# A change to a kernel

A Trainium2 kernel in raw Bass. Each change is traced through the code before it is run; then its result is given, and at the end why.

## The inputs

From the reference program:

~~~python
kernel_name = 'mk_audio_tower_d1_tok_audfeat768_r4_e9f6dd'
~~~

The reference program's inputs, by name, type and shape:

~~~text
x: float32 [8, 1024, 192]
L0_tok_w: float32 [192, 1]
L0_tok_b: float32 [1]
L0_attn_Wq: float32 [4, 192, 192]
L0_attn_bq: float32 [4, 192]
L0_attn_Wk: float32 [4, 192, 192]
L0_attn_bk: float32 [4, 192]
L0_attn_Wv: float32 [4, 192, 192]
L0_attn_bv: float32 [4, 192]
L0_attn_Wc: float32 [4, 192, 192]
L0_attn_bc: float32 [4, 192]
L0_attn_Wo: float32 [4, 192, 192]
L0_attn_bo: float32 [4, 192]
L0_attn_g1: float32 [4, 192]
L0_attn_b1: float32 [4, 192]
L0_attn_Wi: float32 [4, 192, 768]
L0_attn_bi: float32 [4, 768]
L0_attn_Wo2: float32 [4, 768, 192]
L0_attn_bo2: float32 [4, 192]
L0_attn_g2: float32 [4, 192]
L0_attn_b2: float32 [4, 192]
L0_ffn_enc_w: float32 [192, 64]
L0_ffn_enc_b: float32 [64]
L0_ffn_sw_w: float32 [64, 8]
L0_ffn_sw_b: float32 [8]
L0_ffn_w1: float32 [8, 192, 64]
L0_ffn_b1: float32 [8, 64]
L0_ffn_w2: float32 [8, 64, 192]
L0_ffn_b2: float32 [8, 192]
~~~

## The kernel

This version passes the check below. Parts that the changes do not touch are left out, as marked.

~~~python
from contextlib import ExitStack
import concourse.bass as bass
from concourse import mybir
ALU = mybir.AluOpType
ACT = mybir.ActivationFunctionType
F32 = mybir.dt.float32
BF16 = mybir.dt.bfloat16
I32 = mybir.dt.int32
AX = mybir.AxisListType
B, N, D = 8, 1024, 192
KEEP = int(round(N * 0.7))
L, H, DH = 4, 12, 16
F = 768
R, E = 64, 8
LN_EPS, BLOCK_EPS = 1e-5, 1e-12
T = 6
P = 120
S = T * P
HALF = S // 2
MT = 2
# ... lines 21 to 26 stand in the diff
SLOTS = STEPS + B + 1
Q_PARTS = (0, 0, 0, 1, 1, 2)
K_PARTS = (0, 1, 2, 0, 1, 0)
# ... lines 30 to 36 stand in the diff
def kept(t):
    return P if t < FULL else LAST
class Tally:
    def __init__(self, sem, before=0):
        self.sem, self.before, self.count = sem, before, 0
    def add(self, instruction, by=1):
        instruction.then_inc(self.sem, by)
        self.count += by
# ... lines 45 to 62 stand in the diff
    link(nc.vector.tensor_tensor(spread[:], stats[:, :, 1], stats[:, :, 4], ALU.subtract))
# ... lines 64 to 70 left out
def sort_tokens(nc, x, tok_w, tok_b, scores_d, sorted_d, state_d):
    with ExitStack() as ctx:
        sb = lambda name, shape, dt=F32: ctx.enter_context(nc.sbuf_tensor("so_" + name, shape, dt))
# ... lines 74 to 82 left out
        before = sb("before", [128, 128])
# ... lines 84 to 107 left out
        moments = sem("moments")
# ... lines 109 to 167 left out
        def _(dve):
# ... lines 169 to 205 left out
            for b in range(B):
# ... lines 207 to 211 left out
                combine_stats(nc, dve, done, stats, mean_var, mean_gap, D).then_inc(moments, 1)
                dve.wait_ge(moments, b + 1)
                dve.wait_ge(rstd_ready, b + 1)
                for t in range(T):
                    xt = kept_x[:, b, t * D:(t + 1) * D]
# ... lines 217 to 237 stand in the diff
        sem = lambda name: ctx.enter_context(nc.semaphore("la_" + name))
        q_stack = sb("q_stack", [ROWS, H, S], BF16)
        k_stack = sb("k_stack", [ROWS, H, S], BF16)
# ... lines 241 to 244 left out
        resid = sb("resid", [P, T, D])
        x1 = sb("x1", [P, T, D])
        xT = sb("xT", [DM, MT, S])
        featT = sb("featT", [DM, MT, S])
        ctxt = sb("ctx", [P, T, D])
# ... lines 250 to 253 left out
        v_aug = sb("v_aug", [P, T, H, 32])
        o_sb = sb("o_sb", [128, HALF])
# ... lines 256 to 265 left out
        ident = sb("ident", [128, 128])
# ... lines 267 to 275 stand in the diff
        mean_gap = sb("mean_gap", [P, T])
        eps = sb("eps", [P, T])
# ... lines 278 to 285 stand in the diff
        ffn_loaded = sem("ffn_loaded")
        qk_loaded = sem("qk_loaded")
        c_loaded = sem("c_loaded")
        m_loaded = sem("m_loaded")
# ... lines 290 to 294 left out
        o_copied = sem("o_copied")
        bank_full = sem("bank_full")
        bank_free = sem("bank_free")
# ... lines 298 to 300 left out
        max_ready = sem("max_ready")
        moments1 = sem("moments1")
        moments2 = sem("moments2")
# ... lines 304 to 308 left out
        resid_mid = sem("resid_mid")
# ... lines 310 to 321 left out
        def job_base(n):
            return n * STEP_JOBS + PRO_JOBS
        @block.sync
        def _(sp):
# ... lines 326 to 351 left out
            def store_parts(operand, count):
                sp.wait_ge(parts_ready, count)
# ... lines 354 to 356 left out
            def load_stack(stack, operand, order, loaded):
# ... lines 358 to 363 stand in the diff
            store_parts(1, 2)
# ... lines 365 to 368 left out
            with sp.Fori(0, STEPS) as n:
                sp.wait_ge(pv_done, n * STEP_TILES + TILE_CREDIT)
                sp.wait_ge(parts_stored, 16 * 9 * (n + 1))
                load_stack(q_stack, 0, Q_PARTS, qk_loaded)
                load_stack(k_stack, 2, K_PARTS, qk_loaded)
# ... lines 374 to 392 stand in the diff
            sp.dma_start(state_d[STEPS - 1].rearrange("(p t) d -> p t d", t=T), x1[:]).then_inc(x_stored, 16)
            sp.wait_ge(x_stored, 16 * (STEPS + 1) + 1)
            sp.wait_ge(parts_stored, 16 * 9 * (STEPS + 1))
            sp.wait_ge(c_loaded, 16 * 12 * (STEPS + 1))
            sp.wait_ge(proj_loaded, 16 * N_PROJ * (STEPS + 1))
        @block.tensor
        def _(pe):
            def mm(out, a, b, start=True, stop=True):
# ... lines 401 to 407 stand in the diff
                    for half in range(2):
                        bank = take(ring)
                        for t in range(3):
                            last = nc.tensor.transpose(job_ps[0:DM, bank, t * P:(t + 1) * P],
                                                       src[:, half * 3 + t, m * DM:(m + 1) * DM], ident[0:P, 0:P])
                        last.then_inc(bank_full, 1)
# ... lines 414 to 428 left out
            def scores(kind, tile, unit, gh, kt, pair):
                g, half = divmod(gh, 2)
                pe.wait_ge(exp_done, unit - 1 + UNIT_CREDIT)
                ks, qs, rows = (d_stack, c_stack, KQ) if kind == COS else (k_stack, q_stack, ROWS)
                for j in (2 * pair, 2 * pair + 1):
                    h = g * GH + j
                    diagonal = kind == COS and kt // 3 == half
                    last = mm(score_ps[0:P, j, 0:HALF], ks[0:rows, h, kt * P:(kt + 1) * P],
                              qs[0:rows, h, half * HALF:(half + 1) * HALF], True, not diagonal)
                    if diagonal:
                        at = (kt % 3) * P
                        last = mm(score_ps[0:P, j, at:at + P], ident16[0:P, 0:P], minus_ident[0:P, 0:P], False, True)
                last.then_inc(scores_ready, 1)
            def values(tile, span, gh, kt):
# ... lines 443 to 452 stand in the diff
                bank = take(ring)
                pe.wait_ge(o_copied, copies)
                for t in range(3):
                    last = nc.tensor.transpose(job_ps[0:P, bank, t * 128:(t + 1) * 128], o_sb[:, t * P:(t + 1) * P], ident[:])
                last.then_inc(bank_full, 1)
            def max_tile(ring, i):
                if i is None:
                    return
                h, qt, half = i // (2 * T), (i // 2) % T, i % 2
                bank = take(ring)
                if half == 0:
                    out, keys = job_ps[0:P, bank, 0:HALF], k_stack[0:KQ, h, 0:HALF]
                else:
# ... lines 466 to 480 stand in the diff
                    if i == 0:
                        pe.wait_ge(bank_free, ring.before + ring.count - 1 + BANK_CREDIT)
                    for t in (2 * i, 2 * i + 1):
                        for k in range(MT):
                            last = mm(job_ps[0:P, bank, (t % 2) * D:(t % 2 + 1) * D], featT[:, k, t * P:(t + 1) * P],
                                      wo[:, k, :], k == 0, k == 1)
                    last.then_inc(bank_full, 1)
            def mlp_in(ring, i):
# ... lines 489 to 492 left out
                for k in range(MT):
                    last = mm(job_ps[:, bank, 0:HALF], wi[:, k, m * 128:(m + 1) * 128],
                              featT[:, k, half * HALF:(half + 1) * HALF], k == 0, k == 1)
                last.then_inc(bank_full, 1)
            def mlp_out(ring, i, n):
                pe.wait_ge(gelu_done, n + 1)
                bank = take(ring)
                for t in (2 * i, 2 * i + 1):
                    for k in range(FM):
# ... lines 502 to 508 stand in the diff
            project_cv(ring, 0)
# ... lines 510 to 512 left out
            turn_features(ring, c_tok)
# ... lines 514 to 553 stand in the diff
                                    turn_features(ring, ctxt)
                                if gh == 0 and kt == 5:
                                    pe.wait_ge(ffn_loaded, 16 * N_FFN * (n + 1))
# ... lines 557 to 564 stand in the diff
                            else:
# ... lines 566 to 568 left out
                                    project_t(ring, wq, kt - 2)
# ... lines 570 to 582 stand in the diff
            output_projection(ring)
            pe.wait_ge(normed1, T * (STEPS + 1))
# ... lines 585 to 590 left out
        def _(act):
# ... lines 592 to 598 stand in the diff
                            tile = n * STEP_TILES + (kind * SPANS + gh) * T + kt
                            unit = n * STEP_UNITS + ((kind * SPANS + gh) * T + kt) * 2
                            for pair in range(2):
                                act.wait_ge(scores_ready, unit + pair + 1)
                                if pair == 0:
                                    act.wait_ge(pv_done, tile - 2 + TILE_CREDIT)
                                nc.scalar.activation(prob[:, kt % 3, 2 * pair:2 * pair + 2, :],
                                                     score_ps[0:P, 2 * pair:2 * pair + 2, 0:HALF], ACT.Exp,
                                                     scale=-1.0 if kind == COS else 1.0).then_inc(exp_done, 1)
# ... lines 608 to 610 left out
        def _(dve):
            def full(ring):
                bank, use = ring.take()
                dve.wait_ge(bank_full, use)
                return bank
# ... lines 616 to 655 left out
            def unit_c(count):
                dve.wait_ge(c_norm_ready, count)
                view = c_tok[:, :, :].rearrange("p t (h d) -> p (t h) d", d=DH)
                nc.vector.tensor_tensor(view, view, c_norm[:, :, None].broadcast_to([P, T * H, DH]),
                                        ALU.mult).then_inc(c_unit, 1)
            def place_v(count):
                dve.wait_ge(pv_done, count)
                nc.vector.tensor_copy(v_aug[:, :, :, 0:DH].rearrange("p t h d -> p (t h) d"),
# ... lines 664 to 670 stand in the diff
                sums = job_ps[0:P, bank, 0:3 * 128].rearrange("p (t j c) -> p t j c", t=3, j=GH)
# ... lines 672 to 675 left out
                nc.vector.tensor_tensor(out, sums[:, :, :, 0:DH], recip[:, :, :, None].broadcast_to([P, 3, GH, DH]),
                                        ALU.mult).then_inc(bank_free, 1)
# ... lines 678 to 689 stand in the diff
                dve.wait_ge(vec, done.now())
                combine_stats(nc, dve, done, stats, mean_var, mean_gap, D).then_inc(moments, 1)
            def norm_rows(moments, rstd_ready, normed, n):
                dve.wait_ge(moments, n + 1)
# ... lines 694 to 697 left out
            def take_max(ring, i):
                if i is None:
# ... lines 700 to 710 stand in the diff
                    dve.wait_ge(vec, done.now())
                    done.add(nc.vector.tensor_copy(max_part[:, 0:T, i, :], view(0)))
                    dve.wait_ge(vec, done.now())
# ... lines 714 to 724 stand in the diff
                nc.vector.tensor_scalar(hid[:, m, half * HALF:(half + 1) * HALF], job_ps[:, bank, 0:HALF],
                                        bi_col[:, m:m + 1], None, ALU.add).then_inc(bank_free, 1)
            done = Tally(vec)
            done.add(nc.vector.memset(v_aug[:], 0.0))
# ... lines 729 to 735 stand in the diff
            nc.vector.memset(max_part[:], 0.0).then_inc(x_stored, 1)
# ... lines 737 to 743 stand in the diff
            for m in range(MT):
# ... lines 745 to 753 left out
            split(16 * 6, ring.count + BANK_CREDIT)
# ... lines 755 to 779 stand in the diff
                            if kind == COS:
                                if gh == 0 and kt == 3:
                                    dve.wait_ge(ctx_ready, SPANS * n + 1)
                                    copy_turned(ring, featT)
# ... lines 784 to 802 stand in the diff
# ... lines 803 to 806 left out
                                if gh == 2 and kt == 1:
                                    dve.wait_ge(parts_ready, 3 * n + 4)
# ... lines 809 to 815 stand in the diff
                                        split(16 * (9 * n + 15), ring.before + ring.count + BANK_CREDIT)
# ... lines 817 to 836 stand in the diff
            order = Tally(pool)
            def after(instruction):
                gp.wait_ge(pool, order.add(instruction))
# ... lines 840 to 843 left out
            def root(moments, ready, n):
                gp.wait_ge(moments, n + 1)
# ... lines 846 to 879 left out
            order = Tally(pool, start + 5 * STEPS)
# ... lines 881 to 883 left out
            root(moments2, rstd2, STEPS)
            result(STEPS)
# ... lines 886 to 892 stand in the diff
        sem = lambda name: ctx.enter_context(nc.semaphore("ex_" + name))
# ... lines 894 to 909 left out
        total = sb("total", [P, T])
        prob = sb("prob", [P, T, E])
        prob_max = sb("prob_max", [P, T])
        first = sb("first", [P, E])
# ... lines 914 to 921 left out
# ... lines 922 to 928 stand in the diff
        bank_full = sem("bank_full")
        bank_free = sem("bank_free")
        vec = sem("vec")
        moments = sem("moments")
# ... lines 933 to 943 left out
        def _(sp):
# ... lines 945 to 953 left out
            for k in range(MT):
# ... lines 955 to 966 stand in the diff
# ... lines 967 to 969 left out
        def _(gp):
            nc.gpsimd.memset(ident[:], 0.0).then_inc(pool, 1)
            nc.gpsimd.memset(spread[:], 1.0).then_inc(pool, 1)
            for e in range(E):
                nc.gpsimd.memset(first[:, e:e + 1], float(E - e)).then_inc(consts, 1)
# ... lines 975 to 984 left out
            with gp.Fori(0, B) as b:
                gp.wait_ge(moments, b + 1)
# ... lines 987 to 990 left out
        def _(pe):
            def mm(out_, a, b_, start=True, stop=True):
                return nc.tensor.matmul(out_, a, b_, start=start, stop=stop)
# ... lines 994 to 1006 stand in the diff
                        bank = take()
                        for t in range(3):
                            last = nc.tensor.transpose(job_ps[0:DM, bank, t * P:(t + 1) * P],
                                                       y[:, half * 3 + t, m * DM:(m + 1) * DM], ident[0:P, 0:P])
                        last.then_inc(bank_full, 1)
# ... lines 1012 to 1045 left out
                for i in range(3):
                    bank = take()
                    for t in (2 * i, 2 * i + 1):
# ... lines 1049 to 1051 left out
                        last = mm(to, onehotT[:, t * P:(t + 1) * P], b2[:], False, True)
                    last.then_inc(bank_full, 1)
                assert ring.count == EX_JOBS
        @block.scalar
        def _(act):
# ... lines 1057 to 1074 stand in the diff
                def full():
                    bank, use = ring.take()
                    dve.wait_ge(bank_full, use)
                    return bank
# ... lines 1079 to 1091 left out
                for m in range(MT):
                    for half in range(2):
                        bank = full()
                        nc.vector.tensor_copy(yT[:, m, half * HALF:(half + 1) * HALF],
                                              job_ps[0:DM, bank, 0:HALF]).then_inc(bank_free, 1)
                for half in range(2):
                    bank = full()
                    nc.vector.tensor_scalar(encT[:, half * HALF:(half + 1) * HALF], job_ps[0:R, bank, 0:HALF],
                                            enc_b[:, 0:1], None, ALU.add).then_inc(bank_free, 1)
# ... lines 1101 to 1107 stand in the diff
                    for half in range(2):
                        bank = full()
# ... lines 1110 to 1125 left out
                for c in range(EC):
                    for half in range(2):
                        bank = full()
                        part = hid[:, c, half * HALF:(half + 1) * HALF]
                        nc.vector.tensor_tensor(part, part, job_ps[:, bank, 0:HALF], ALU.mult).then_inc(bank_free, 1)
                dve.wait_ge(out_stored, 32 * b + 1)
                for i in range(3):
                    bank = full()
                    for t in (2 * i, 2 * i + 1):
# ... lines 1135 to 1137 left out
                        if t % 2:
# ... lines 1139 to 1145 stand in the diff
    sorted_d = nc.dram_tensor("sorted_scratch", (B * N, D), F32, kind="Internal").ap()
    state_d = nc.dram_tensor("state_scratch", (SLOTS, S, D), F32, kind="Internal").ap()
# ... lines 1148 to 1177 left out
~~~

## The check

Each version is built for the chip and then run in the instruction-level simulator with its race detector on. The run must end, and the outputs must be finite and agree with the reference within bounds. A version can fail by a data race, a semaphore race, a deadlock, NaN or inf, wrong values, a read of memory that it has not written, or a refusal by the build. The simulator fills memory that was never written with NaN and refuses most reads of bytes that still belong to an earlier tile. The race detector takes semaphore waits and drains, with what follows from them, as order. Queue order serves between TensorE's matmuls and transposes, except in the row-tile case below; on another engine it does not order a compute instruction's write after an earlier compute instruction's read, whatever the distance. It also counts as data races, when nothing orders them, two engines on one PSUM bank and 32-partition quadrant, reads included; two matmuls from different row tiles of one tiling mode into one bank and quadrant; and two Pool instructions in which different Q7 cores both read or both write the same 16 partitions, the cores being counted from each operand's start partition. A wait on an engine's compute instruction covers its earlier compute instructions. Most reads of SBUF or PSUM bytes last written under another tensor's name are refused, padding included.

## Change 1, to the kernel above

~~~diff
--- before.py
+++ after.py
@@ -21,6 +21,7 @@
 DM = D // MT
 FM = F // 128
 XT = N // 128
+COS, DOT = 0, 1
 GROUPS, GH = 3, 4
 SPANS = GROUPS * 2
 STEPS = L * B
@@ -30,7 +31,7 @@
 KQ = len(Q_PARTS) * DH
 ROWS = KQ + 3
 MAX_TILES = H * T * 2
-MAX_PER_TILE = 5
+GROUP_TILES = GH * T * 2
 HIDDEN_AT = (0, 3, 5)
 LAST = (KEEP - 1) // T
 FULL = KEEP - LAST * T
@@ -45,18 +46,21 @@
         return self.before + self.count
     def now(self):
         return self.before + self.count
-def max_tile_at(gh, kt, i):
-    n = ((gh - 1) * T + kt) * MAX_PER_TILE + i
-    return n if gh and n < MAX_TILES else None
+def max_tile_at(kind, gh, kt, i):
+    if kind == COS:
+        n = ((gh - 2) * T + kt) * 4 + i
+        return n if gh >= 2 and i < 4 else None
+    n = 2 * GROUP_TILES + (gh * T + kt) * 3 + i
+    return n if n < 3 * GROUP_TILES and i < 3 else None
 def hidden_at(gh, kt):
     return ((gh - 2) * len(HIDDEN_AT) + HIDDEN_AT.index(kt)) if gh >= 2 and kt in HIDDEN_AT else None
 class Ring:
-    def __init__(self, before=0):
-        self.before, self.count = before, 0
+    def __init__(self, depth, before=0, bank=0):
+        self.depth, self.before, self.bank, self.count = depth, before, bank, 0
     def take(self):
         k = self.count
         self.count += 1
-        return k % 2, self.before + k + 1
+        return (self.bank + k) % self.depth, self.before + k + 1
 def combine_stats(nc, dve, done, stats, mean_var, spread, width):
     def link(instruction):
         dve.wait_ge(done.sem, done.add(instruction))
@@ -217,21 +221,31 @@
                     nc.vector.tensor_scalar(xt, xt, mean_var[:, t, 0:1], rstd[:, t:t + 1],
                                             ALU.subtract, ALU.mult).then_inc(normed, 1)
                 dve.wait_ge(normed, T * (b + 1))
-COS, DOT = 0, 1
 SPAN_UNITS = T * 2
 STEP_UNITS = 2 * SPANS * SPAN_UNITS
 STEP_TILES = 2 * SPANS * T
 STEP_SPANS = 2 * SPANS
 PRO_JOBS = 4 + T + 4 + 4 + 4
 TAIL_JOBS = 4 + 3 + 4 + FM * 2 + 3
-STEP_JOBS = PRO_JOBS + TAIL_JOBS + STEP_SPANS + MAX_TILES + 2
-COS_JOBS = 4 + 3 + 4 + 2 * FM + SPANS + MAX_TILES
-TURNED_MAX_JOBS = COS_JOBS + 2
-DOT_JOBS = TURNED_MAX_JOBS + 4 + T + 1 + 3
-UNIT_CREDIT, TILE_CREDIT, BANK_CREDIT = 2, 3, 2
-VEC_PRO, VEC_STEP = 18, 57
+STEP_JOBS = PRO_JOBS + TAIL_JOBS + STEP_SPANS + MAX_TILES + GROUPS
+MAX_DONE_AT = ((COS, 4, 0), (DOT, 0, 0), (DOT, 2, 4))
+MAX_TURNED_AT = ((COS, 4, 1), (DOT, 0, 1), (DOT, 2, 5))
+def jobs_at(kind, gh, kt):
+    n = sum(max_tile_at(kind, gh, kt, i) is not None for i in range(4)) + (kt == 2) + ((kind, gh, kt) in MAX_TURNED_AT)
+    if kind == COS:
+        n += {(0, 3): 4, (0, 5): 3, (1, 5): 4}.get((gh, kt), 0) + (hidden_at(gh, kt) is not None)
+    else:
+        n += {(0, 3): 1, (0, 4): 1, (0, 5): 1, (1, 2): 2, (1, 3): 2, (2, 1): 4, (4, 3): 2, (4, 4): 2}.get((gh, kt), 0)
+    return n
+def jobs_through(kind, gh, kt):
+    order = [(s, g, t) for s in (COS, DOT) for g in range(SPANS) for t in range(T)]
+    n = sum(jobs_at(*at) for at in order[:order.index((kind, gh, kt)) + 1])
+    return n + (4 + T if kind == DOT else 0)
+UNIT_CREDIT, TILE_CREDIT, OUT_CREDIT = 2, 3, 1
+BANKS = BANK_CREDIT = 3
+VEC_PRO, VEC_STEP = 18, 67
 N_PROJ, N_FFN = 9, 13
-assert STEP_JOBS % 2 == 0 and PRO_JOBS % 2 == 0
+assert STEP_JOBS % BANKS == 0 and jobs_through(DOT, SPANS - 1, T - 1) == STEP_JOBS
 def layers(nc, w, parts_d, state_d):
     with ExitStack() as ctx:
         sb = lambda name, shape, dt=F32: ctx.enter_context(nc.sbuf_tensor("la_" + name, shape, dt))
@@ -267,9 +281,9 @@
         ident16 = sb("ident16", [128, 128], BF16)
         minus_ident = sb("minus_ident", [128, 128], BF16)
         minus_half = sb("minus_half", [P, T * H])
-        neg_max = sb("neg_max", [P, 2, T * H])
-        max_part = sb("max_part", [P, T + 1, 3, H], BF16)
-        maxT = sb("maxT", [3 * H, S], BF16)
+        neg_max = sb("neg_max", [P, GROUPS, 2, T * GH])
+        max_part = sb("max_part", [P, 2 * T - 1, 3, GH], BF16)
+        maxT = sb("maxT", [3 * GH, GROUPS, S], BF16)
         recip = sb("recip", [P, 3, GH])
         stats = sb("stats", [P, T, 6])
         mean_var = sb("mean_var", [P, T, 2])
@@ -278,8 +292,8 @@
         rstd = sb("rstd", [P, T])
         c_norm = sb("c_norm", [P, T * H])
         score_ps = ctx.enter_context(nc.psum_tensor("la_score", [128, GH, 512], F32))
-        out_ps = ctx.enter_context(nc.psum_tensor("la_out", [128, 2, 512], F32))
-        job_ps = ctx.enter_context(nc.psum_tensor("la_job", [128, 2, 512], F32))
+        out_ps = ctx.enter_context(nc.psum_tensor("la_out", [128, 512], F32))
+        job_ps = ctx.enter_context(nc.psum_tensor("la_job", [128, BANKS, 512], F32))
         job16 = job_ps[:, :, :].bitcast(BF16)
         consts = sem("consts")
         proj_loaded = sem("proj_loaded")
@@ -358,6 +372,11 @@
                 for i, p in enumerate(order):
                     sp.dma_start(stack[i * DH:(i + 1) * DH, :, :],
                                  parts_d[operand, p].rearrange("(h d) s -> d h s", d=DH)).then_inc(loaded, 16)
+            def load_max(n, g):
+                sp.wait_ge(bank_free, job_base(n) + jobs_through(*MAX_TURNED_AT[g]) + BANK_CREDIT)
+                for i in range(3):
+                    sp.dma_start(q_stack[KQ + i:KQ + i + 1, g * GH:(g + 1) * GH, :],
+                                 maxT[i * GH:(i + 1) * GH, g, :]).then_inc(m_loaded, 16)
             load_projection(bass.ds(0, 1), bass.ds(STEPS, 1))
             load_mlp(bass.ds(0, 1), bass.ds(STEPS, 1))
             store_parts(0, 1)
@@ -374,19 +393,19 @@
                 sp.wait_ge(x_stored, 16 * n + 1)
                 sp.wait_ge(bank_free, job_base(n) + BANK_CREDIT)
                 load_projection(bass.ds(((n + 1) // B) % L, 1), bass.ds(slot_of_input(n + 1), 1))
-                sp.wait_ge(bank_free, job_base(n) + TURNED_MAX_JOBS + BANK_CREDIT)
-                for i in range(3):
-                    sp.dma_start(q_stack[KQ + i:KQ + i + 1, :, :], maxT[i * H:(i + 1) * H, :]).then_inc(m_loaded, 16)
+                load_max(n, 0)
+                load_max(n, 1)
                 store_parts(0, 3 * n + 4)
                 store_parts(1, 3 * n + 5)
                 sp.wait_ge(scores_ready, n * STEP_UNITS + STEP_UNITS // 2)
                 sp.wait_ge(parts_stored, 16 * (9 * n + 15))
                 load_stack(c_stack, 1, Q_PARTS, c_loaded)
                 load_stack(d_stack, 1, K_PARTS, c_loaded)
+                load_max(n, 2)
                 sp.wait_ge(x_out, n + 1)
                 sp.dma_start(state_d[bass.ds(slot_of_output(n), 1)].rearrange("a (p t) d -> p (a t) d", t=T),
                              x1[:]).then_inc(x_stored, 16)
-                sp.wait_ge(bank_free, job_base(n) + DOT_JOBS + BANK_CREDIT)
+                sp.wait_ge(bank_free, job_base(n) + jobs_through(DOT, 0, 5) + BANK_CREDIT)
                 load_mlp(bass.ds(n // B, 1), bass.ds(slot_of_input(n), 1))
                 store_parts(2, 3 * n + 6)
             sp.wait_ge(x_out, STEPS + 1)
@@ -401,7 +420,7 @@
                 return nc.tensor.matmul(out, a, b, start=start, stop=stop)
             def take(ring):
                 bank, use = ring.take()
-                pe.wait_ge(bank_free, use - 2 + BANK_CREDIT)
+                pe.wait_ge(bank_free, use)
                 return bank
             def turn_features(ring, src):
                 for m in range(MT):
@@ -443,10 +462,10 @@
                 g = gh // 2
                 pe.wait_ge(exp_done, 2 * tile + 2 + UNIT_CREDIT)
                 if kt == 0:
-                    pe.wait_ge(o_copied, span - 1 + BANK_CREDIT)
+                    pe.wait_ge(o_copied, span + OUT_CREDIT)
                 rows = kept(kt)
                 for j in range(GH):
-                    last = mm(out_ps[32 * j:32 * j + 32, gh % 2, 0:HALF], v_aug[0:rows, kt, g * GH + j, :],
+                    last = mm(out_ps[32 * j:32 * j + 32, 0:HALF], v_aug[0:rows, kt, g * GH + j, :],
                               prob[0:rows, kt % 3, j, :], kt == 0, kt == T - 1)
                 last.then_inc(pv_done, 1)
             def turn_out(ring, copies):
@@ -466,15 +485,14 @@
                     out = job_ps[0:P, bank, 0:3 * LAST]
                     keys = k_stack[0:KQ, h, HALF:S].rearrange("p (t k) -> p t k", t=3)[:, :, 0:LAST]
                 mm(out, q_stack[0:KQ, h, qt * P:(qt + 1) * P], keys).then_inc(bank_full, 1)
-            def turn_max(ring):
-                for half in range(2):
-                    bank = take(ring)
-                    for t in range(3):
-                        q = half * 3 + t
-                        last = nc.tensor.transpose(job16[0:6 * H, bank, t * P:(t + 1) * P],
-                                                   max_part[:, q:q + 2, :, :].rearrange("p t a h -> p (t a h)"),
-                                                   ident16[0:P, 0:P])
-                    last.then_inc(bank_full, 1)
+            def turn_max(ring, count):
+                bank = take(ring)
+                pe.wait_ge(max_ready, count)
+                for t in range(T):
+                    last = nc.tensor.transpose(job16[0:3 * GH * T, bank, t * P:(t + 1) * P],
+                                               max_part[:, t:t + T, :, :].rearrange("p t a h -> p (t a h)"),
+                                               ident16[0:P, 0:P])
+                last.then_inc(bank_full, 1)
             def output_projection(ring):
                 for i in range(3):
                     bank = take(ring)
@@ -502,7 +520,7 @@
                         last = mm(job_ps[0:P, bank, (t % 2) * D:(t % 2 + 1) * D], hid[:, k, t * P:(t + 1) * P],
                                   wo2[:, k, :], k == 0, k == FM - 1)
                 last.then_inc(bank_full, 1)
-            ring = Ring(0)
+            ring = Ring(BANKS)
             pe.wait_ge(consts, 1)
             pe.wait_ge(proj_loaded, 16 * N_PROJ)
             turn_features(ring, x_in)
@@ -514,40 +532,43 @@
             for m in range(MT):
                 project_t(ring, wk, m)
             assert ring.count == PRO_JOBS
+            pe.wait_ge(c_loaded, 16 * 12)
+            for pair in range(2):
+                scores(COS, 0, pair, 0, 0, pair)
             with pe.Fori(0, STEPS) as n:
-                ring = Ring(job_base(n))
+                ring = Ring(BANKS, job_base(n), PRO_JOBS % BANKS)
                 for kind in (COS, DOT):
                     if kind == COS:
-                        pe.wait_ge(c_loaded, 16 * 12 * (n + 1))
                         pe.wait_ge(v_ready, n + 1)
                     else:
-                        pe.wait_ge(max_ready, n + 1)
-                        turn_max(ring)
                         pe.wait_ge(proj_loaded, 16 * N_PROJ * (n + 2))
                         turn_features(ring, x_in)
                         project_cv(ring, n)
-                        pe.wait_ge(m_loaded, 16 * 3 * (n + 1))
                     for gh in range(SPANS):
                         span = n * STEP_SPANS + kind * SPANS + gh
                         for kt in range(T):
                             tile = n * STEP_TILES + (kind * SPANS + gh) * T + kt
                             unit = n * STEP_UNITS + ((kind * SPANS + gh) * T + kt) * 2
-                            if kind == COS and gh == 1 and kt == 0:
+                            if kind == DOT and gh % 2 == 0 and kt == 0:
+                                pe.wait_ge(m_loaded, 16 * 3 * (GROUPS * n + gh // 2 + 1))
+                            if kind == COS and gh == 2 and kt == 0:
                                 pe.wait_ge(qk_loaded, 16 * 12 * (n + 1))
-                            scores(kind, tile, unit, gh, kt, 0)
-                            if kind == COS:
-                                max_tile(ring, max_tile_at(gh, kt, 0))
-                            scores(kind, tile, unit + 1, gh, kt, 1)
-                            if kind == COS:
-                                max_tile(ring, max_tile_at(gh, kt, 1))
+                            first = kind == COS and gh == 0 and kt == 0
+                            if not first:
+                                scores(kind, tile, unit, gh, kt, 0)
+                            max_tile(ring, max_tile_at(kind, gh, kt, 0))
+                            if not first:
+                                scores(kind, tile, unit + 1, gh, kt, 1)
+                            max_tile(ring, max_tile_at(kind, gh, kt, 1))
                             if kt:
                                 values(tile - 1, span, gh, kt - 1)
                             elif gh:
                                 values(tile - 1, span - 1, gh - 1, T - 1)
-                            if kind == COS:
-                                max_tile(ring, max_tile_at(gh, kt, 2))
+                            max_tile(ring, max_tile_at(kind, gh, kt, 2))
+                            if (kind, gh, kt) in MAX_TURNED_AT:
+                                turn_max(ring, GROUPS * n + MAX_TURNED_AT.index((kind, gh, kt)) + 1)
                             if kt == 2:
-                                turn_out(ring, span + BANK_CREDIT)
+                                turn_out(ring, span + OUT_CREDIT)
                             if kind == COS:
                                 if gh == 0 and kt == 3:
                                     pe.wait_ge(ctx_ready, SPANS * n + 1)
@@ -557,8 +578,7 @@
                                     output_projection(ring)
                                 if hidden_at(gh, kt) is not None:
                                     mlp_in(ring, hidden_at(gh, kt))
-                                max_tile(ring, max_tile_at(gh, kt, 3))
-                                max_tile(ring, max_tile_at(gh, kt, 4))
+                                max_tile(ring, max_tile_at(kind, gh, kt, 3))
                                 if gh == 1 and kt == 5:
                                     pe.wait_ge(normed1, T * (n + 1))
                                     turn_features(ring, x1)
@@ -570,13 +590,18 @@
                                 if gh == 2 and kt == 1:
                                     pe.wait_ge(c_unit, n + 2)
                                     turn_features(ring, c_tok)
-                                if gh == 3 and kt in (3, 4):
+                                if gh == 4 and kt in (3, 4):
                                     project_t(ring, wk, kt - 3)
+                            assert ring.count == jobs_through(kind, gh, kt), (kind, gh, kt, ring.count)
+                    if kind == DOT:
+                        pe.wait_ge(c_loaded, 16 * 12 * (n + 2))
+                        for pair in range(2):
+                            scores(COS, 0, (n + 1) * STEP_UNITS + pair, 0, 0, pair)
                     last_tile = n * STEP_TILES + (kind + 1) * SPANS * T - 1
                     values(last_tile, n * STEP_SPANS + (kind + 1) * SPANS - 1, SPANS - 1, T - 1)
                 assert ring.count == STEP_JOBS
-            ring = Ring(job_base(STEPS))
-            turn_out(ring, STEP_SPANS * STEPS + BANK_CREDIT)
+            ring = Ring(BANKS, job_base(STEPS), PRO_JOBS % BANKS)
+            turn_out(ring, STEP_SPANS * STEPS + OUT_CREDIT)
             pe.wait_ge(ctx_ready, SPANS * STEPS + 1)
             turn_features(ring, ctxt)
             pe.wait_ge(ffn_loaded, 16 * N_FFN * (STEPS + 1))
@@ -592,7 +617,7 @@
             with act.Fori(0, STEPS) as n:
                 for kind in (COS, DOT):
                     if kind == DOT:
-                        act.wait_ge(bank_free, job_base(n) + COS_JOBS + BANK_CREDIT)
+                        act.wait_ge(bank_free, job_base(n) + jobs_through(COS, SPANS - 1, T - 1) + BANK_CREDIT)
                         nc.scalar.activation(hid[:], hid[:], ACT.Gelu).then_inc(gelu_done, 1)
                     for gh in range(SPANS):
                         for kt in range(T):
@@ -664,7 +689,7 @@
                                       v_next[:, :, :].rearrange("p t (h d) -> p (t h) d", d=DH)).then_inc(v_ready, 1)
             def copy_out(span, gh):
                 dve.wait_ge(pv_done, (span + 1) * T + TILE_CREDIT)
-                nc.vector.tensor_copy(o_sb[:], out_ps[:, gh % 2, 0:HALF]).then_inc(o_copied, 1)
+                nc.vector.tensor_copy(o_sb[:], out_ps[:, 0:HALF]).then_inc(o_copied, 1)
             def add_out(ring, kind, gh, count):
                 g, half = divmod(gh, 2)
                 bank = full(ring)
@@ -678,12 +703,12 @@
                 dve.wait_ge(bank_free, ring.before + ring.count + BANK_CREDIT)
                 if kind == DOT:
                     nc.vector.tensor_tensor(target, target, partial[:, :, :], ALU.add).then_inc(ctx_ready, 1)
-            def take_rows(ring, moments):
-                for i in range(3):
-                    bank = full(ring)
-                    nc.vector.tensor_tensor(x1[:, 2 * i:2 * i + 2, :],
-                                            job_ps[0:P, bank, 0:2 * D].rearrange("p (t d) -> p t d", t=2),
-                                            resid[:, 2 * i:2 * i + 2, :], ALU.add).then_inc(bank_free, 1)
+            def take_rows(ring, i):
+                bank = full(ring)
+                nc.vector.tensor_tensor(x1[:, 2 * i:2 * i + 2, :],
+                                        job_ps[0:P, bank, 0:2 * D].rearrange("p (t d) -> p t d", t=2),
+                                        resid[:, 2 * i:2 * i + 2, :], ALU.add).then_inc(bank_free, 1)
+            def row_moments(ring, moments):
                 dve.wait_ge(bank_free, ring.before + ring.count + BANK_CREDIT)
                 for t in range(T):
                     done.add(nc.vector.bn_stats(stats[:, t, :], x1[:, t, :]))
@@ -700,11 +725,11 @@
                     return
                 h, qt, half = i // (2 * T), (i // 2) % T, i % 2
                 bank = full(ring)
-                at = qt * H + h
-                nc.vector.tensor_reduce(neg_max[:, half, at:at + 1], job_ps[0:P, bank, 0:HALF if half == 0 else 3 * LAST],
+                g, at = h // GH, qt * GH + h % GH
+                nc.vector.tensor_reduce(neg_max[:, g, half, at:at + 1], job_ps[0:P, bank, 0:HALF if half == 0 else 3 * LAST],
                                         AX.X, ALU.max, negate=True).then_inc(bank_free, 1)
-            def split_max():
-                view = lambda i: neg_max[:, i, :].rearrange("p (t h) -> p t h", h=H)
+            def split_max(g):
+                view = lambda i: neg_max[:, g, i, :].rearrange("p (t h) -> p t h", h=GH)
                 dve.wait_ge(bank_free, ring.before + ring.count + BANK_CREDIT)
                 done.add(nc.vector.tensor_tensor(view(0), view(0), view(1), ALU.min))
                 for i in range(2):
@@ -714,11 +739,9 @@
                     done.add(nc.vector.tensor_tensor(view(0), view(0), max_part[:, 0:T, i, :], ALU.subtract))
                 dve.wait_ge(vec, done.now())
                 nc.vector.tensor_copy(max_part[:, 0:T, 2, :], view(0)).then_inc(max_ready, 1)
-            def take_turned_max(ring):
-                for half in range(2):
-                    bank = full(ring)
-                    nc.vector.tensor_copy(maxT[:, half * HALF:(half + 1) * HALF],
-                                          job16[0:3 * H, bank, 0:HALF]).then_inc(bank_free, 1)
+            def take_turned_max(ring, g):
+                bank = full(ring)
+                nc.vector.tensor_copy(maxT[:, g, :], job16[0:3 * GH, bank, 0:S]).then_inc(bank_free, 1)
             def take_hidden(ring, i):
                 m, half = divmod(i, 2)
                 bank = full(ring)
@@ -729,7 +752,7 @@
             dve.wait_ge(vec, done.now())
             nc.vector.memset(v_aug[:, :, :, DH:DH + 1], 2.0).then_inc(bank_free, BANK_CREDIT)
             nc.vector.memset(k_stack[KQ:ROWS, :, :], 1.0).then_inc(pv_done, TILE_CREDIT)
-            nc.vector.memset(o_sb[:], 1.0).then_inc(o_copied, BANK_CREDIT)
+            nc.vector.memset(o_sb[:], 1.0).then_inc(o_copied, OUT_CREDIT)
             nc.vector.memset(ctxt[:], 0.0).then_inc(exp_done, UNIT_CREDIT)
             dve.wait_ge(exp_done, UNIT_CREDIT)
             done.add(nc.vector.memset(recip[:], 1.0))
@@ -737,7 +760,7 @@
             dve.wait_ge(x_stored, 1)
             dve.wait_ge(consts, 1)
             dve.wait_ge(proj_loaded, 16 * N_PROJ)
-            ring = Ring(0)
+            ring = Ring(BANKS)
             copy_turned(ring, xT)
             take_cv(ring)
             dve.wait_ge(squares, 1)
@@ -755,25 +778,25 @@
             place_v(TILE_CREDIT)
             assert ring.count == PRO_JOBS and done.count == VEC_PRO, done.count
             with dve.Fori(0, STEPS) as n:
-                ring = Ring(job_base(n))
+                ring = Ring(BANKS, job_base(n), PRO_JOBS % BANKS)
                 done = Tally(vec, n * VEC_STEP + VEC_PRO)
                 for kind in (COS, DOT):
                     if kind == DOT:
-                        split_max()
-                        take_turned_max(ring)
                         copy_turned(ring, xT)
                         dve.wait_ge(parts_ready, 3 * n + 3)
                         take_cv(ring)
                     for gh in range(SPANS):
                         span = n * STEP_SPANS + kind * SPANS + gh
                         for kt in range(T):
-                            if kind == COS:
-                                take_max(ring, max_tile_at(gh, kt, 0))
-                                take_max(ring, max_tile_at(gh, kt, 1))
+                            if (kind, gh, kt) in MAX_DONE_AT:
+                                split_max(MAX_DONE_AT.index((kind, gh, kt)))
+                            take_max(ring, max_tile_at(kind, gh, kt, 0))
+                            take_max(ring, max_tile_at(kind, gh, kt, 1))
                             if kt == 0 and gh:
                                 copy_out(span - 1, gh - 1)
-                            if kind == COS:
-                                take_max(ring, max_tile_at(gh, kt, 2))
+                            take_max(ring, max_tile_at(kind, gh, kt, 2))
+                            if (kind, gh, kt) in MAX_TURNED_AT:
+                                take_turned_max(ring, MAX_TURNED_AT.index((kind, gh, kt)))
                             if kt == 2:
                                 before_kind, before_gh = (kind, gh - 1) if gh else (1 - kind, SPANS - 1)
                                 add_out(ring, before_kind, before_gh, span)
@@ -784,19 +807,23 @@
                                 if gh == 0 and kt == 5:
                                     dve.wait_ge(resid_in, n + 1)
                                     dve.wait_ge(x_stored, 16 * n + 1)
-                                    take_rows(ring, moments1)
+                                    for i in range(3):
+                                        take_rows(ring, i)
+                                    row_moments(ring, moments1)
                                 if hidden_at(gh, kt) is not None:
                                     take_hidden(ring, hidden_at(gh, kt))
-                                take_max(ring, max_tile_at(gh, kt, 3))
-                                take_max(ring, max_tile_at(gh, kt, 4))
+                                take_max(ring, max_tile_at(kind, gh, kt, 3))
                                 if gh == 1 and kt == 3:
                                     norm_rows(moments1, rstd1, normed1, n)
                                 if gh == 1 and kt == 5:
                                     copy_turned(ring, featT, g1_col, b1_col)
                             else:
-                                if gh == 0 and kt == 3:
-                                    dve.wait_ge(resid_mid, n + 1)
-                                    take_rows(ring, moments2)
+                                if gh == 0 and kt >= 3:
+                                    if kt == 3:
+                                        dve.wait_ge(resid_mid, n + 1)
+                                    take_rows(ring, kt - 3)
+                                    if kt == 5:
+                                        row_moments(ring, moments2)
                                 if gh == 1 and kt in (2, 3):
                                     if kt == 2:
                                         dve.wait_ge(squares, n + 2)
@@ -809,7 +836,7 @@
                                     copy_turned(ring, opT_view)
                                     split(16 * (9 * n + 12), ring.before + ring.count + BANK_CREDIT)
                                     norm_rows(moments2, rstd2, normed2, n)
-                                if gh == 3 and kt in (3, 4):
+                                if gh == 4 and kt in (3, 4):
                                     dve.wait_ge(parts_ready, 3 * n + 5)
                                     take_operand(ring, kt - 3, bk_col, 1.0)
                                     if kt == 4:
@@ -817,20 +844,24 @@
                     copy_out(n * STEP_SPANS + (kind + 1) * SPANS - 1, SPANS - 1)
                 place_v((n + 1) * STEP_TILES + TILE_CREDIT)
                 assert ring.count == STEP_JOBS and done.count == VEC_STEP, done.count
-            ring = Ring(job_base(STEPS))
+            ring = Ring(BANKS, job_base(STEPS), PRO_JOBS % BANKS)
             done = Tally(vec, STEPS * VEC_STEP + VEC_PRO)
             add_out(ring, DOT, SPANS - 1, 0)
             dve.wait_ge(ctx_ready, SPANS * STEPS + 1)
             copy_turned(ring, featT)
             dve.wait_ge(resid_in, STEPS + 1)
             dve.wait_ge(x_stored, 16 * STEPS + 1)
-            take_rows(ring, moments1)
+            for i in range(3):
+                take_rows(ring, i)
+            row_moments(ring, moments1)
             norm_rows(moments1, rstd1, normed1, STEPS)
             copy_turned(ring, featT, g1_col, b1_col)
             for i in range(2 * FM):
                 take_hidden(ring, i)
             dve.wait_ge(resid_mid, STEPS + 1)
-            take_rows(ring, moments2)
+            for i in range(3):
+                take_rows(ring, i)
+            row_moments(ring, moments2)
             norm_rows(moments2, rstd2, normed2, STEPS)
         @block.gpsimd
         def _(gp):
@@ -886,7 +917,8 @@
 EC = E * R // 128
 EX_JOBS = 4 + 2 + 1 + 2 + 2 * EC + 2 * EC + 3
 EX_VEC = 24
-assert EX_JOBS % 2 == 0
+EX_BANKS = 4
+assert EX_JOBS % EX_BANKS == 0
 def experts(nc, w, sorted_d, state_d, out):
     with ExitStack() as ctx:
         sb = lambda name, shape, dt=F32: ctx.enter_context(nc.sbuf_tensor("ex_" + name, shape, dt))
@@ -922,7 +954,7 @@
         eps = sb("eps", [P, T])
         rstd = sb("rstd", [P, T])
         minus_half = sb("minus_half", [P, T])
-        job_ps = ctx.enter_context(nc.psum_tensor("ex_job", [128, 2, 512], F32))
+        job_ps = ctx.enter_context(nc.psum_tensor("ex_job", [128, EX_BANKS, 512], F32))
         consts = sem("consts")
         w_loaded = sem("w_loaded")
         x_loaded = sem("x_loaded")
@@ -955,12 +987,12 @@
                 sp.dma_start(w1[:, k, :, :], w["ew1"][:, k * DM:(k + 1) * DM, :].rearrange("e p r -> p e r")
                              ).then_inc(w_loaded, 16)
             with sp.Fori(0, B) as b:
-                sp.wait_ge(bank_free, EX_JOBS * b + BANK_CREDIT)
+                sp.wait_ge(bank_free, EX_JOBS * b + EX_BANKS)
                 sp.dma_start(h[:], sorted_d.rearrange("(b n) d -> b n d", n=N)[bass.ds(b, 1), 0:S, :]
                              .rearrange("a (p t) d -> p (a t) d", t=T)).then_inc(x_loaded, 16)
                 sp.dma_start(attn[:], state_d[bass.ds(b + STEPS - B, 1)].rearrange("a (p t) d -> p (a t) d", t=T)
                              ).then_inc(x_loaded, 16)
-                sp.wait_ge(bank_free, EX_JOBS * (b + 1) + BANK_CREDIT)
+                sp.wait_ge(bank_free, EX_JOBS * (b + 1) + EX_BANKS)
                 sp.dma_start(out[bass.ds(b, 1), 0:LAST * T, :].rearrange("a (p t) d -> p (a t) d", t=T),
                              result[0:LAST, :, :]).then_inc(out_stored, 16)
                 sp.dma_start(out[bass.ds(b, 1), LAST * T:KEEP, :], result[LAST:LAST + 1, 0:FULL, :]
@@ -994,13 +1026,13 @@
             pe.wait_ge(w_loaded, 16 * (7 + MT))
             pe.wait_ge(consts, E + 3)
             with pe.Fori(0, B) as b:
-                ring = Ring(b * EX_JOBS)
+                ring = Ring(EX_BANKS, b * EX_JOBS)
                 def take():
                     bank, use = ring.take()
-                    pe.wait_ge(bank_free, use - 2 + BANK_CREDIT)
+                    pe.wait_ge(bank_free, use)
                     return bank
                 def copied():
-                    pe.wait_ge(bank_free, ring.before + ring.count + BANK_CREDIT)
+                    pe.wait_ge(bank_free, ring.before + ring.count + EX_BANKS)
                 pe.wait_ge(normed, T * (b + 1))
                 for m in range(MT):
                     for half in range(2):
@@ -1057,18 +1089,18 @@
             with act.Fori(0, B) as b:
                 act.wait_ge(logits_ready, b + 1)
                 nc.scalar.activation(prob[:], logit[:], ACT.Exp).then_inc(exp_done, 1)
-                act.wait_ge(bank_free, b * EX_JOBS + 7 + 2 * EC + BANK_CREDIT)
+                act.wait_ge(bank_free, b * EX_JOBS + 7 + 2 * EC + EX_BANKS)
                 nc.scalar.activation(hid[:], hid[:], ACT.Gelu).then_inc(gelu_done, 1)
         @block.vector
         def _(dve):
-            nc.vector.memset(total[:], 0.0).then_inc(bank_free, BANK_CREDIT)
+            nc.vector.memset(total[:], 0.0).then_inc(bank_free, EX_BANKS)
             nc.vector.memset(top[:], 0.0).then_inc(out_stored, 1)
             dve.wait_ge(out_stored, 1)
-            dve.wait_ge(bank_free, BANK_CREDIT)
+            dve.wait_ge(bank_free, EX_BANKS)
             dve.wait_ge(w_loaded, 16 * (7 + MT))
             dve.wait_ge(consts, E + 3)
             with dve.Fori(0, B) as b:
-                ring = Ring(b * EX_JOBS)
+                ring = Ring(EX_BANKS, b * EX_JOBS)
                 done = Tally(vec, b * EX_VEC)
                 def link(instruction):
                     dve.wait_ge(vec, done.add(instruction))
@@ -1101,7 +1133,7 @@
                 bank = full()
                 nc.vector.tensor_tensor(logit[:], job_ps[0:P, bank, 0:T * E].rearrange("p (t e) -> p t e", e=E),
                                         sw_b[:, None, :].broadcast_to([P, T, E]), ALU.add).then_inc(bank_free, 1)
-                dve.wait_ge(bank_free, ring.before + ring.count + BANK_CREDIT)
+                dve.wait_ge(bank_free, ring.before + ring.count + EX_BANKS)
                 link(nc.vector.tensor_reduce(top[:], logit[:], AX.X, ALU.max))
                 nc.vector.tensor_tensor(logit[:], logit[:], by_expert(top), ALU.subtract).then_inc(logits_ready, 1)
                 for c in range(EC):
@@ -1139,7 +1171,7 @@
                             row.then_inc(bank_free, 1)
                         else:
                             done.add(row)
-                dve.wait_ge(bank_free, ring.before + ring.count + BANK_CREDIT)
+                dve.wait_ge(bank_free, ring.before + ring.count + EX_BANKS)
                 assert ring.count == EX_JOBS and done.count == EX_VEC, done.count
 def audio_tower(nc, w, out):
     scores_d = nc.dram_tensor("scores_scratch", (B * XT, 128), F32, kind="Internal").ap()
~~~

### Trace

1. The hunks in order.
 - Constants: `COS, DOT` move up; `GROUP_TILES` replaces `MAX_PER_TILE`; `max_tile_at` gains a kind; `Ring` gains depth and start bank.
 - Counts: `STEP_JOBS`, `jobs_at`, `jobs_through`, `OUT_CREDIT = 1`, `BANKS = 3`, `VEC_STEP = 67`.
 - Buffers: `neg_max`, `max_part` and `maxT` go per group; `out_ps` becomes one bank and `job_ps` three.
 - SP: `load_max` per group, with groups 0 and 1 before the part stores and group 2 after the c/d loads.
 - PE: new `take`; one `turn_max` per group; the first two COS score units of a step are issued ahead; max tiles spill into DOT; the `wk` projection moves to gh 4.
 - ACT: new Gelu threshold. DVE: mirrored order, with `take_rows` one bank at a time plus `row_moments`.
 - Experts: `EX_BANKS = 4`.

2. Job totals. FM = 6, so PRO_JOBS = 22 and TAIL_JOBS = 4+3+4+12+3 = 26. STEP_JOBS = 22+26+12+144+3 = 207, and 207 % 3 = 0. By position: COS max tiles 24·4 = 96; DOT max tiles 48; `kt == 2` gives 12; turned max 3; COS extras 11+12 = 23; DOT extras 3+4+4+4 = 15; the DOT opening 10. The sum is 207, so the assert holds.

3. Does a bank get rewritten early? PE job m waits `bank_free >= m+1`. The credit is 3, so m-2 jobs are freed, which includes job m-3, the last user of that bank. The first jobs 0, 1, 2 need 1, 2, 3. Job 22 opens the loop at bank 22 % 3 = 1, matching `PRO_JOBS % BANKS`; step 1 starts at 229 % 3 = 1. The tail uses the same start. This closes.

4. PSUM space: scores 4, out 1, job 3, in all 8 banks. The experts use 4. EX_JOBS = 9+8+8+3 = 28 and 28 % 4 = 0. The changed expert waits carry credit 4. Lines 1012 to 1045 are left out; `copied()` itself has the new credit.

5. Can the single `out_ps` bank collide between PE writes and the DVE copy? Span s waits `o_copied >= s+1`, meaning copies 0..s-1 beyond credit 1. The copy waits `pv_done >= (s+1)*6+3`. At span 0 the memset supplies the 1. At gh 1 and later DVE copies span s-1 at kt 0, after max tiles 0 and 1; PE has issued the last values there before max tile 2, and first needs the bank at kt 1. There is neither overlap nor cycle. `turn_out` at kt 2 waits s+1, and the next copy into `o_sb` waits for later PE values, which cover the earlier transposes.

6. Queue agreement. PE takes max 0, max 1, max 2, `turn_max`, `turn_out`, phase jobs, hidden, max 3, then features. DVE takes the same sequence. In DOT, `take_rows` takes one bank at kt 3, 4, 5; the matching PE lines 566 to 568 are left out, but the PE assertion requires `jobs_through`, which has one job at each.

7. Are the group maxima complete when split? Group 0 is tiles 0..47, ending at COS gh 3 kt 5; the split is at (4,0). Group 1 ends at COS (5,5), split at DOT (0,0). DOT tile 96 starts at (0,0), and 143 is at gh·6+kt = 15, thus (2,3); the split is at (2,4). Each split first waits for all frees. It adds 5 vector counts; three splits give 15 where one gave 5, and 57+10 = 67.

8. Transposes and shapes. `max_part` has 11 time slots; t = 5 reads 5..10. A slice is 6·12 = 72 columns, and output rows 0..11 are slot t's three parts of four heads. Six transposes fill 720 bf16 = 1440 bytes of a 2048-byte bank; each run is even. `maxT[i*4:(i+1)*4, g, :]` holds 4·720 elements, as does the stack slice. The padding is written by the memset of `max_part`.

9. Can `max_part`, `neg_max` or `maxT` be overwritten under a reader? The next split follows DVE's `bank_full` wait in `take_turned_max`, hence the earlier PE transposes. Those waited on `max_ready`, hence the final read of `neg_max`. `maxT` group g is rewritten one step later, after PE waited on `m_loaded` for that group and DVE waited on later PE jobs. This closes on waits, not on DVE queue order.

10. Can group 1's DMAs satisfy the group 0 wait? The Trainium skill's page on DMA warns that in-flight transfers sharing a semaphore can fill each other's count. At n = 0 PE waits 48 at DOT (0,0). Group 1's DMAs wait for bank_free through DOT (0,1), whose jobs PE issues only after that wait. Group 1's threshold 96 is met before group 2's job at (2,5), and 144 is waited at gh 4 before the next step's group 0. Every wait sees only its own batch.

11. Does SP stall? After group 1 it awaits `parts_ready` 3n+4 and 3n+5, made at DOT gh 1 and gh 2 kt 1. Then come the c/d loads, then group 2 at (2,5), needed only at gh 4. The k split at gh 4 waits for stores already issued. `store_parts(2, 3n+6)` is last. No cycle appears.

12. Early scores. The pre-loop wait is `c_loaded >= 192`. At the end of step n the wait is `192*(n+2)`, supplied by that step's c/d load. Pair 0 with unit U needs `exp_done >= U+1`, hence exp U-2; pair 1 needs exp U-1. ACT can do both without `values(last)`, since its `pv_done` wait reaches only three tiles back. The c/d reload still waits for all COS scores of its step: n·144·2/2 is not the count; STEP_UNITS = 2·6·12 = 144, so the threshold is 144n+72, and the two early units belong to that 72. The final surplus pair reads the last loaded stacks, has its exp credit, and nothing consumes it.

13. Are q and k stacks safe? Their reload waits for all of the prior step's pv tiles, behind every DOT score and max tile on PE. `load_max` writes rows 96..98; max tiles read rows 0..95. DOT scores of a group wait for its DMA.

14. Remaining consumers. Gelu waits for all COS jobs, including hidden 11 at gh 5 kt 5. `load_mlp` waits through (DOT,0,5), the third `mlp_out`. `row_moments` waits for all three row additions. Does the constants' readiness hold for the earlier COS scores? PE waits on `consts`; lines writing `ident16` are left out. SBUF growth is 2880 bytes for `maxT`, less 240 for `max_part`.

15. No printed line yields a fault. The riskiest new access is the early COS score write into `score_ps` and its read of the c/d stacks; `scores`' exp wait and `c_loaded` 192(n+2) close it. The forecast is that the version passes, with residual doubt in omitted constant setup and expert lines.

Verdict before the run: it passes the check (chance of passing: 82 in 100).

### Result

The version passed the check.

## Why change 1 passed

A near version produced NaN or inf:

~~~text
NonfiniteError: la_recip has 1920 nonfinite elements, 8.333333333333332%
~~~

From that version to this one (the hunks that bear on the fault; 3 others are left out):

~~~diff
--- before.py
+++ after.py
@@ -704,10 +704,10 @@
                 if kind == DOT:
                     nc.vector.tensor_tensor(target, target, partial[:, :, :], ALU.add).then_inc(ctx_ready, 1)
-            def take_rows(ring, moments):
-                for i in range(3):
-                    bank = full(ring)
-                    nc.vector.tensor_tensor(x1[:, 2 * i:2 * i + 2, :],
-                                            job_ps[0:P, bank, 0:2 * D].rearrange("p (t d) -> p t d", t=2),
-                                            resid[:, 2 * i:2 * i + 2, :], ALU.add).then_inc(bank_free, 1)
+            def take_rows(ring, i):
+                bank = full(ring)
+                nc.vector.tensor_tensor(x1[:, 2 * i:2 * i + 2, :],
+                                        job_ps[0:P, bank, 0:2 * D].rearrange("p (t d) -> p t d", t=2),
+                                        resid[:, 2 * i:2 * i + 2, :], ALU.add).then_inc(bank_free, 1)
+            def row_moments(ring, moments):
                 dve.wait_ge(bank_free, ring.before + ring.count + BANK_CREDIT)
                 for t in range(T):
@@ -817,7 +819,10 @@
                                     copy_turned(ring, featT, g1_col, b1_col)
                             else:
-                                if gh == 0 and kt == 3:
-                                    dve.wait_ge(resid_mid, n + 1)
-                                    take_rows(ring, moments2)
+                                if gh == 0 and kt >= 3:
+                                    if kt == 3:
+                                        dve.wait_ge(resid_mid, n + 1)
+                                    take_rows(ring, kt - 3)
+                                    if kt == 5:
+                                        row_moments(ring, moments2)
                                 if gh == 1 and kt in (2, 3):
                                     if kt == 2:
~~~

The easiest place to break is the DOT half, where `jobs_at` gives one extra job at each of `(0, 3)`, `(0, 4)`, `(0, 5)`, between max tiles. `Ring.take` pairs PE and DVE only by position, so both must take jobs in one order. The passing DVE keeps it with `take_rows(ring, kt - 3)`, and with `row_moments` only at kt 5.

PE order from kt 3 is tiles 105 to 107, row job 0, tiles 108 to 110, row job 1, tiles 111 to 113, row job 2. The near version's `take_rows` took three banks at kt 3: row job 0, then tiles 108 and 109, as rows for `x1`. Its `take_max` calls for 108 to 113 then reduced tile 110, row job 1, tiles 111, 112, 113 and row job 2. Totals agree again after kt 5, so waits and the end assertion cannot catch it.

Those six tiles are head 9, query tiles 0 to 2, in group 2. A wrong maximum feeds `ACT.Exp` in DOT gh 4, and `la_recip` turns nonfinite. The message fits: 23040 is 120·3·4·16 and 1920 is 120·16, so 120 reciprocals, likely one query tile of head 9. Overflow or a zero sum is not shown. The rule, equal job order on both queues, comes from the code.

The trace in hindsight. The forecast was right. Step 6 decided it: it compared the two queues' order and saw "one bank at kt 3, 4, 5" against one job at each position in `jobs_through`. That is the line whose absence broke the near version. Recounted: 207 jobs, 28 expert jobs, 5 vector counts per split and `VEC_STEP` 67, group 2 ending at (2,3), 144 units per step, 2880 bytes less 240. Step 6 leaned on left-out PE lines 566 to 568, though the printed assertion fixes the counts there; steps 4 and 14 name left-out expert and constant lines. The pass settles those doubts for the simulator, and also the early COS scores that step 15 ranked riskiest. On a chip this is not run.

To carry over. When a change spreads or moves jobs on a shared ring of PSUM banks, list the takes of producer and consumer job by job between the other jobs; equal counts and a final assertion do not show equal order.
